# Decayed linear attention and a gated feed-forward layer with sandwich normalisation

A Trainium2 kernel in raw Bass, and a series of changes to it. Each change is traced through the code, then its result is given.

The tokens are cut into units of `TOK` = 256, each made of `T` = 2 tiles of 128. Each engine first runs `ahead(k)` for `LEAD` = 14 units, which normalises the input, projects query, key and value, and spills them to DRAM; slots follow in which attention of unit `s`, output projection of unit `s - 1` and the feed-forward part of unit `s - 2` overlap. The sync queue carries most of the loads, spills and transposes, the tensor engine multiplies fp16 high and low halves into PSUM banks, the scalar engine makes the high halves and applies normalisations and SiLU, the pool engine makes many of the low halves and the inverse deviations, and the vector engine evacuates PSUM, takes the statistics and makes other low halves. Buffers such as `vv`, `p32`, `y2`, `b_s`, `b_gate` and `b_up` are reused from unit to unit. Only named semaphores with running counts order the engines and the DMAs, so every call has to be issued the number of times that its waiters count on.

## The inputs

The reference program's inputs, by name, type and shape:

~~~text
L0_attn_x: float32 [4, 1024, 512]
L0_attn_w_qkv: float32 [1536, 512]
L0_attn_b_qkv: float32 [1536]
L0_attn_w_out: float32 [512, 512]
L0_attn_b_out: float32 [512]
L0_ffn_gate_w: float32 [512, 1536]
L0_ffn_up_w: float32 [512, 1536]
L0_ffn_down_w: float32 [1536, 512]
L0_ffn_gate_scale: float32 [1536]
L0_ffn_up_scale: float32 [1536]
L0_ffn_down_scale: float32 [512]
~~~

## The kernel

This version passes the check below. Parts that the changes do not touch are left out, as marked.

~~~python
from contextlib import ExitStack
import numpy as np
import concourse.bass as bass
from concourse import mybir
F32 = mybir.dt.float32
F16 = mybir.dt.float16
U32 = mybir.dt.uint32
ALU = mybir.AluOpType
ACT = mybir.ActivationFunctionType
AX = mybir.AxisListType
P = 128
D = 512
KT = D // P
I = 1536
IT = I // P
H = 16
DH = D // H
HG = P // DH
TOK = 256
T = TOK // P
EPS = 1e-5
P_SHIFT = 20
EXPONENT = 0x7F800000
# ... lines 24 to 26 left out
LEAD = 14
STATE_SHIFT = 17
def sandwich(nc, x, w_qkv_t, b_qk, b_v, w_out_t, b_out, gate_w, up_w, down_w, gate_s, up_s, down_s,
# ... lines 30 to 35 left out
    with ExitStack() as ctx:
        def sb(name, shape, dt=F32):
            return ctx.enter_context(nc.sbuf_tensor(name, shape, dt))
        def sem(name):
            return ctx.enter_context(nc.semaphore(name))
        dram_qk = nc.dram_tensor("dram_qk", [units, 2, 2, P, KT * TOK], F16, kind="Internal").ap()
        dram_kd = nc.dram_tensor("dram_kd", [units, 2, P, KT * TOK], F16, kind="Internal").ap()
        dram_v = nc.dram_tensor("dram_v", [units, T, P, 2 * D], F16, kind="Internal").ap()
# ... lines 44 to 107 left out
        bank = [ctx.enter_context(nc.psum_tensor(f"bank{n}", [P, D], F32)) for n in range(6)]
        att = ctx.enter_context(nc.psum_tensor("att", [P, 2 * D], F32))
# ... lines 110 to 164 left out
        N_TAB, N_SCL = 3, 3
# ... lines 166 to 168 left out
                engine.wait_ge(done, count)
        def piece_in(n):
            w, k = (gate_w, up_w, down_w)[n // 4], n % 4
            if n < 8:
                return w[k * P:(k + 1) * P, :]
            return w[3 * k * P:3 * (k + 1) * P, :].rearrange("(c p) n -> p c n", p=P)
        def stage_for(n):
            return f_stage[n % 3] if n < 8 else f_stage[n % 3].rearrange("p (c n) -> p c n", n=D)
        def piece_out(n):
            if n < 8:
                return (gate_q, up_q)[n // 4][:, n % 4]
            return down_q[:, 3 * (n % 4):3 * (n % 4) + 3].rearrange("p c n -> p (c n)")
        UNIT_STEPS = {6: ((0, 0),), 7: ((0, 1),), 8: ((0, 2),), 9: ((0, 3),),
                      11: ((1, 0),), 12: ((1, 1), (1, 2)), 13: ((1, 3),)}
        def x_src(n):
            return xr[:, n % 2]
        def x_half(n):
            if n % 2:
                return hl_1[:, :]
            return p32[:, :].rearrange("p t d -> p (t d)").bitcast(F16).rearrange("p (t s d) -> p t s d", t=T, s=2)
        x_odd = xr[:, 2].rearrange("p t d -> p (t d)").bitcast(F16).rearrange("p (s k t) -> p s k t", s=2, k=KT)
        def x_mov(n):
            return x_odd if n % 2 else o_t[:, :]
        def o_mov(u):
            return o_t[:, :] if u else x1_hl[:, 1]
# ... lines 194 to 199 left out
        def v_bank(n, t):
            return b_s[t][:, :] if n < LEAD else (b_gate, b_up)[t][:, :]
        def att_out(part):
            return att[:, :].rearrange("p (h s d) -> p h s d", s=2, d=DH)[:, :, part]
        def heads(g):
# ... lines 205 to 211 left out
        last_tile = out_u[units - 1, T - 1]
        def cols(h):
            return slice(h * D // 2, (h + 1) * D // 2)
        def third(w, part, half):
            return w[:, 2 * half:2 * half + 2, part * D:(part + 1) * D]
        def strip(j):
# ... lines 218 to 225 left out
        def states(s, c):
            n = T * s + c
            return n - n // chunks
        block = ctx.enter_context(nc.Block())
        @block.sync
        def _(sp):
            def load_x(n):
                at_least(sp, x_lo_d, 2 * (n - 1))
                if n == 2:
                    sp.wait_ge(x_first_mm, 2)
                sp.dma_start(x_src(n), x_u[n]).then_inc(x_in[n % 2], 16)
            def turned(half, t):
                return half[:, :, t * P:(t + 1) * P]
            def turn_x(n):
                for t in range(T):
                    sp.wait_ge(x_lo_d, 2 * n + t + 1)
                    if t == 0:
                        at_least(sp, v_mm, 2 * (n - 1))
                    sp.dma_start_transpose(turned(x_mov(n).rearrange("p s k t -> p (s k) t"), t),
                                           x_half(n)[:, t].rearrange("p s d -> p (s d)")
                                           ).then_inc(x_turned[n % 2], 16)
# ... lines 247 to 277 left out
                                 ).then_inc(kd_spilled, 16)
            def spill_v(n):
                for t in range(T):
                    sp.wait_ge(v_lo_d, 2 * n + t + 1)
                    sp.dma_start(dram_v[n, t], vv[:, t]).then_inc(v_spilled[t], 16)
            def may_load(s):
                if s >= 2:
                    sp.wait_ge(score_mm, 8 * (s - 1))
                    sp.wait_ge(carry_mm, carries(s - 1, 0))
                    sp.wait_ge(state_mm, states(s - 1, 0))
                    sp.wait_ge(att_mm, 2 * (s - 1))
                else:
                    sp.wait_ge(wout_lo_d, 1)
                    sp.wait_ge(*((f_q_d, 12) if s else (w_lo_d, 6)))
            def load_stack(s, which, parts):
                sp.wait_ge(*((k_spilled if which else q_spilled), 32 * (s + 1)))
                for r in range(4):
                    sp.dma_start(stacks[s % 2][DH * r:DH * (r + 1), which].rearrange("d (j g) t -> d j (g t)", g=KT),
                                 dram_qk[s, which, parts[r]].rearrange("(j d) f -> d j f", d=DH)
                                 ).then_inc(stack_in[s % 2], 16)
            def load_q(s):
                for part in range(2):
                    sp.dma_start(qn[:, s % 2, part].rearrange("p k t -> p (k t)"), dram_qk[s, 0, part]
                                 ).then_inc(q_in[s % 2], 16)
            def load_v(s):
                for t in range(T):
                    sp.wait_ge(v_spilled[t], 16 * (s + 1))
                sp.dma_start(vva[s % 2], dram_v[s].rearrange("t p c -> p t c")).then_inc(v_in[s % 2], 16)
            def load_kt(s):
                sp.wait_ge(kd_spilled, 32 * (s + 1))
                sp.dma_start_transpose(kt[s % 2].rearrange("p t s d -> p t (s d)"),
                                       dram_kd[s].rearrange("s p (g t) -> (s p g) t", g=KT)).then_inc(kt_in[s % 2], 16)
            def load_unit(s, step=None):
                if step in (None, 0):
# ... lines 312 to 329 left out
            def store(v, t):
                sp.wait_ge(fin_d, 2 * v + t + 1)
                sp.dma_start(out_u[v, t], y2[:, t]).then_inc(stored[t], 16)
            def load_piece(n):
                at_least(sp, f_q_d, n - 2)
                sp.dma_start(stage_for(n), piece_in(n)).then_inc(f_in[n % 3], 16)
            def ahead(k):
                if k + 3 < units:
                    load_x(k + 3)
                if k:
                    spill_v(k - 1)
                    if 3 <= k + 2 < 12:
                        load_piece(k + 2)
                spill_q(k)
                spill_k(k)
                if k + 2 < units:
                    turn_x(k + 2)
                spill_kd(k)
                if k == 0:
                    sp.dma_start(bo[:, :], b_out).then_inc(wout_in, 16)
                    for dst, src in ((mask[:, :, :], mask_c), (decay_q[:, :], decay_q_c), (lam[:, :], lam_c)):
                        sp.dma_start(dst, src).then_inc(tab_in, 16)
            for t, landed in enumerate((x_first_in, x_in[0])):
                sp.dma_start(x_src(0)[:, t], x_u[0, :, t]).then_inc(landed, 16)
            for k in range(KT):
                sp.dma_start(w_stage[:, k], w_qkv_t[k * P:(k + 1) * P, :]).then_inc(w_in[k], 16)
            load_x(1)
            turn_x(0)
            sp.dma_start(decay_k[:, :], decay_k_c).then_inc(decay_in, 16)
            load_piece(0)
            load_x(2)
            load_piece(1)
            turn_x(1)
            load_piece(2)
            sp.dma_start(wout_stage, w_out_t.rearrange("(k p) n -> p k n", p=P)).then_inc(wout_in, 16)
            for k in range(LEAD):
                ahead(k)
                if k in UNIT_STEPS:
                    for unit, step in UNIT_STEPS[k]:
                        load_unit(unit, step)
            load_xr(0)
            spill_v(LEAD - 1)
            spill_q(LEAD)
            sp.wait_ge(score_mm, 8)
            load_unit(2, 0)
            load_unit(2, 1)
            turn_o_tile(0, 0)
# ... lines 377 to 408 left out
            sp.wait_ge(last_d, 2)
            sp.dma_start(last_tile[:, cols(1)], y2[:, 1, cols(1)]).then_inc(stored[1], 16)
            sp.wait_ge(stored[0], 16 * units)
            sp.wait_ge(stored[1], 16 * (units + 1))
        @block.scalar
        def _(act):
# ... lines 415 to 419 left out
            def x_normalise_tile(n, t):
                act.wait_ge(rs_d[LN_X], n + 2 if n else t + 1)
                normalised(LN_X, x_src(n)[:, t], x_src(n)[:, t], t).then_inc(nrm_d[LN_X], 1)
            def x_normalise(n):
                for t in range(T):
                    x_normalise_tile(n, t)
            def x_hi_tile(n, t):
                act.wait_ge(nrm_d[LN_X], 2 * n + t + 1)
                nc.scalar.copy(x_half(n)[:, t, 0], x_src(n)[:, t]).then_inc(x_hi_d, 1)
            def x_first_tile(t):
# ... lines 430 to 476 left out
            def probs_hi(s, c, half):
                if c and half == 0:
                    act.wait_ge(att_mm, 2 * s + 1)
                for g in range(2 * half, 2 * half + 2):
                    act.wait_ge(p_d, 8 * s + 4 * c + g + 1)
                    nc.scalar.copy(pr_hl[:, 0, heads(g)], by_head(p32[:, g % 2])).then_inc(p_hi_d, 1)
            def state_hi(s, c):
                if not has_state(s, c):
                    return
                n = states(s, c)
                act.wait_ge(state_u, n + 1)
                if has_carry(s, c):
                    act.wait_ge(carry_mm, carries(s, c) + 1)
                if n == 0:
                    act.wait_ge(state_0, 1)
                for j in range(HG):
                    ins = nc.scalar.activation(state_hl[strip(j), 0, :, strip(j)], state[strip(j)], ACT.Copy,
                                               scale=2.0 ** -STATE_SHIFT)
                ins.then_inc(state_hi_d, 1)
# ... lines 496 to 503 left out
            def o_hi(s):
                for c in range(T):
                    o_hi_tile(s, c)
            def y_normalise(u, t):
                act.wait_ge(rs_d[LN_Y], 2 * u + t + 1)
                normalised(LN_Y, y32[:, t], y32[:, t], t).then_inc(nrm_d[LN_Y], 1)
            def x1_hi(u, t):
                act.wait_ge(rs_d[LN_X1], 2 * u + t + 1)
                act.wait_ge(o_turned[t], 16 * (u + 1))
                normalised(LN_X1, y32[:, t], xr[:, u % 3, t], t).then_inc(nrm_d[LN_X1], 1)
                normalised(LN_X1, hl_1[:, t, 0], xr[:, u % 3, t], t).then_inc(x1_hi_d, 1)
            def y2_normalise(v, t):
                act.wait_ge(rs_d[LN_Y2], 2 * v + t + 1)
                normalised(LN_Y2, y2[:, t], y2[:, t], t).then_inc(nrm_d[LN_Y2], 1)
            def silu(v, i):
                act.wait_ge(gate_mm, 6 * v + i + 1)
                if i:
                    act.wait_ge(h_d, 6 * v + i)
                for j in range(2):
                    ins = nc.scalar.activation(sil[:, j], b_gate[:, j * TOK:(j + 1) * TOK], ACT.Silu,
                                               scale=gs_t[:, 2 * i + j:2 * i + j + 1])
                ins.then_inc(silu_d, 1)
            def h_hi(v, i):
                act.wait_ge(h_d, 6 * v + i + 1)
                nc.scalar.copy(h_hl[:, 0, 2 * i:2 * i + 2].rearrange("p k t -> p (k t)"),
                               h32[:, i % 2]).then_inc(h_hi_d, 1)
# ... lines 530 to 541 left out
            act.dma_start(us_t[:, :], up_s).then_inc(scl_in, 16)
            act.dma_start(ds_t[:, :], down_s).then_inc(scl_in, 16)
            act.wait_ge(w_scale_d, 1)
            for part in (1, 2, 0):
# ... lines 546 to 550 left out
            def ahead(k):
                if k:
                    v_hi(k - 1)
                q_hi(k, 0)
                q_hi(k, 1)
                k_hi(k, 2)
                if k + 2 < units:
                    x_normalise(k + 2)
                k_hi(k, 3)
                if k + 2 < units:
                    x_hi(k + 2)
                kd_hi(k)
                if k == 4:
                    act.wait_ge(wout_scale_d, 1)
                    nc.scalar.activation(wout_hl[:, 0], wout_stage, ACT.Copy, scale=small[:, 18:19]
                                         ).then_inc(wout_hi_d, 1)
# ... lines 567 to 596 left out
                k_hi(n, 3)
                x1_hi(0, 0)
                probs_hi(1, 1, 0)
                x1_hi(0, 1)
                probs_hi(1, 1, 1)
                state_hi(1, 1)
                kd_hi(n)
                v_hi(n)
                o_hi(1)
            def slot(s):
                n, u, v = s + LEAD, s - 1, s - 2
                attends, projects = s < units, u < units
                silu(v, 0)
                if v == units - 1:
                    y2_normalise(v - 1, 0)
                if attends:
                    probs_hi(s, 0, 0)
                    state_hi(s, 0)
                h_hi(v, 0)
                if attends:
                    probs_hi(s, 0, 1)
                silu(v, 1)
                if v >= 1:
                    y2_normalise(v - 1, 1)
                h_hi(v, 1)
                if projects:
                    y_normalise(u, 0)
                silu(v, 2)
                if projects:
                    y_normalise(u, 1)
# ... lines 627 to 633 left out
                if attends:
                    probs_hi(s, 1, 1)
                silu(v, 4)
                if projects:
                    x1_hi(u, 1)
                h_hi(v, 4)
                silu(v, 5)
                if attends:
                    state_hi(s, 1)
                h_hi(v, 5)
                if attends:
                    o_hi(s)
                if v != units - 2:
                    y2_normalise(v, 0)
            first_slot()
            second_slot()
            for s in range(2, units + 2):
                slot(s)
            act.wait_ge(last_d, 1)
            act.dma_start(last_tile[:, cols(0)], y2[:, 1, cols(0)]).then_inc(stored[1], 16)
        @block.tensor
        def _(pe):
            def sum_rows():
                pe.wait_ge(eps_d, 3)
                pe.wait_ge(row_sum_d, 1)
                nc.tensor.matmul(b_gate[:, 0:4], ones, row_sum[:, :], start=True, stop=True).then_inc(row_sum_mm, 1)
            def spread(out, col):
                return nc.tensor.matmul(out, small[:, col:col + 1].to_broadcast([P, P]), eye, start=True, stop=True)
            def spread_w_max():
                pe.wait_ge(w_max, 1)
                spread(b_gate[:, 0:P], 5).then_inc(w_max_all, 1)
            def spread_wout_max():
                pe.wait_ge(wout_max, 1)
# ... lines 667 to 672 left out
            def turn_first(t):
                pe.wait_ge(nrm_d[LN_X], t + 1)
                for k in range(KT):
                    ins = nc.tensor.transpose(b_s[t][:, k * P:(k + 1) * P], x_src(0)[:, t, k * P:(k + 1) * P], eye)
# ... lines 677 to 722 left out
            def scores(s, c, half):
# ... lines 724 to 727 left out
                for g in range(2 * half, 2 * half + 2):
# ... lines 729 to 733 left out
                    ins.then_inc(score_mm, 1)
            def carry_and_state(s, c):
                if c == 0:
                    pe.wait_ge(kt_in[s % 2], 16 * (s // 2 + 1))
# ... lines 738 to 776 left out
            def project(u, t):
                pe.wait_ge(o_turned[t], 16 * (u + 1))
                if t == 0:
                    if u == 0:
                        pe.wait_ge(wout_lo_d, 1)
                    pe.wait_ge(o_d, 2 * u + 2)
                for k in range(KT):
# ... lines 784 to 787 left out
            def gate_up(v, i):
                if i == 0:
                    pe.wait_ge(x1_turned, 32 * (v + 1))
                    if v:
                        pe.wait_ge(y2_d, 2 * v - 1)
                    else:
                        pe.wait_ge(v_d, 2 * units)
# ... lines 795 to 818 left out
                        pe.wait_ge(h_hi_d, 6 * v + 6)
                        pe.wait_ge(h_lo_d, 6 * v + 6)
                    elif t and k == 0:
                        pe.wait_ge(h_d, 6 * v + 6)
                    for part in range(2):
                        ins = nc.tensor.matmul((b_gate, b_up)[t][:, :], h_hl[:, part, k, t * P:(t + 1) * P],
                                               down_q[:, k], start=(k == 0 and part == 0),
                                               stop=(k == IT - 1 and part == 1))
                if last == IT:
                    ins.then_inc(down_mm, 1)
            def down_by_halves(v):
                pe.wait_ge(h_d, 6 * v + 6)
                for h, b in enumerate((b_up, b_gate)):
                    if h:
                        pe.wait_ge(y2_d, 2 * v + 1)
                    for k in range(IT):
                        for part in range(2):
                            ins = nc.tensor.matmul(b[:, cols(h)], h_hl[:, part, k, P:TOK], down_q[:, k, cols(h)],
                                                   start=(k == 0 and part == 0), stop=(k == IT - 1 and part == 1))
                    ins.then_inc(down_mm, 1)
            def ahead(k):
                if k == 3:
                    spread_wout_max()
                if k:
                    project_qk(k, 0)
                    project_qk(k, 1)
                project_qk(k, 2)
                project_qk(k, 3)
                if k == 12:
                    sum_rows()
                project_v(k, 0)
                project_v(k, 1)
# ... lines 851 to 865 left out
            def second_slot():
                n = LEAD + 1
                scores(1, 0, 0)
                project_qk(n, 0)
                project_qk(n, 1)
                carry_and_state(1, 0)
                project(0, 0)
                scores(1, 0, 1)
                project(0, 1)
                project_qk(n, 2)
                project_qk(n, 3)
                attend(1, 0)
                scores(1, 1, 0)
                project_v(n, 0)
                scores(1, 1, 1)
                carry_and_state(1, 1)
                project_v(n, 1)
                attend(1, 1)
# ... lines 884 to 938 left out
        def _(pool):
            def inverse_std(ln, val, cols):
                nc.gpsimd.tensor_tensor(rstd[:, ln, 2, cols], mv[:, ln, cols, 1], eps_t[:, 0, cols],
                                        ALU.add).then_inc(ve_d[ln], 1)
# ... lines 943 to 957 left out
            def inverse_std_of(ln, u, t):
                pool.wait_ge(mv_d[ln], 2 * u + t + 1)
                at_least(pool, x1_hi_d if ln == LN_X1 else nrm_d[ln], 2 * (u - 1) + t + 1)
                inverse_std(ln, 2 * u + t + 1, slice(t, t + 1))
# ... lines 962 to 978 left out
            def kd_lo(n):
                for i in range(2):
                    kd_lo_half(n, i)
            def v_lo(n):
                for t in range(T):
                    pool.wait_ge(v_hi_d, 2 * n + t + 1)
                    halves = vv[:, t].rearrange("p (h s d) -> p h s d", h=H, s=2)
                    nc.gpsimd.tensor_tensor(halves[:, :, 1], v32[:, t].rearrange("p (h d) -> p h d", h=H),
                                            halves[:, :, 0], ALU.subtract).then_inc(v_lo_d, 1)
# ... lines 988 to 996 left out
            def probs_lo_block(s, c, g):
                pool.wait_ge(p_hi_d, 8 * s + 4 * c + g + 1)
                nc.gpsimd.tensor_tensor(pr_hl[:, 1, heads(g)], by_head(p32[:, g % 2]),
                                        pr_hl[:, 0, heads(g)], ALU.subtract).then_inc(p_lo_d, 1)
            def probs_lo(s, c, half):
                for g in range(2 * half, 2 * half + 2):
                    probs_lo_block(s, c, g)
            def residual(u, t):
                pool.wait_ge(nrm_d[LN_Y], 2 * u + t + 1)
                pool.wait_ge(xr_in[u % 3], 16 * (u // 3 + 1))
                nc.gpsimd.tensor_tensor(xr[:, u % 3, t], xr[:, u % 3, t], y32[:, t], ALU.add).then_inc(x1_d, 1)
            def x1_lo(u, t):
                pool.wait_ge(x1_hi_d, 2 * u + t + 1)
                nc.gpsimd.tensor_tensor(hl_1[:, t, 1], y32[:, t], hl_1[:, t, 0], ALU.subtract).then_inc(x1_lo_d, 1)
            def h_lo(v, i):
                pool.wait_ge(h_hi_d, 6 * v + i + 1)
                nc.gpsimd.tensor_tensor(h_hl[:, 1, 2 * i:2 * i + 2].rearrange("p k t -> p (k t)"), h32[:, i % 2],
                                        h_hl[:, 0, 2 * i:2 * i + 2].rearrange("p k t -> p (k t)"),
                                        ALU.subtract).then_inc(h_lo_d, 1)
            def last_root(val):
                nc.gpsimd.tensor_tensor(rstd[:, LN_Y2, 2, 1:2], mv[:, LN_Y2, 1:2, 1], eps_t[:, 0, 1:2],
                                        ALU.add).then_inc(ve_d[LN_Y2], 1)
                pool.wait_ge(ve_d[LN_Y2], val)
                nc.gpsimd.tensor_tensor(rstd[:, LN_Y2, 0, 1:2], rstd[:, LN_Y2, 2, 1:2], eps_t[:, 1, 1:2],
                                        ALU.pow).then_inc(pow_d[LN_Y2], 1)
            def final(v, t):
                pool.wait_ge(nrm_d[LN_Y2], 2 * v + t + 1)
                nc.gpsimd.tensor_tensor(y2[:, t], xr[:, v % 3, t], y2[:, t], ALU.add).then_inc(fin_d, 1)
            nc.gpsimd.memset(eps_t[:, 0, :], EPS).then_inc(eps_d, 1)
            nc.gpsimd.memset(eps_t[:, 1, :], -0.5).then_inc(eps_d, 1)
            nc.gpsimd.memset(ones, 1.0).then_inc(eps_d, 1)
            nc.gpsimd.memset(state_hl[:, :], 0.0).then_inc(state_0, 1)
            pool.wait_ge(eps_d, 3)
            for t in range(T):
                inverse_std_first(t)
# ... lines 1032 to 1034 left out
            def ahead(k):
                if k + 2 < units:
                    inverse_std_x(k + 2)
                if k:
                    v_lo(k - 1)
                q_lo(k, 0)
                q_lo(k, 1)
                if k + 2 < units:
                    x_lo(k + 2)
                kd_lo(k)
                if k == 12:
                    pool.wait_ge(norms_d, 2)
                    nc.gpsimd.tensor_tensor(small[:, 51:52], small[:, 50:51], eps_t[:, 1, 0:1], ALU.pow
                                            ).then_inc(root_d, 1)
            for k in range(LEAD):
                ahead(k)
            pool.wait_ge(tab_in, 16 * N_TAB)
            pool.wait_ge(row_sum_mm, 1)
            def first_slot():
                state_decay(0, 0)
# ... lines 1055 to 1065 left out
            def second_slot():
                n = LEAD + 1
                state_decay(1, 0)
                q_lo(n, 0)
                probs_lo(1, 0, 0)
                q_lo(n, 1)
                inverse_std_of(LN_Y, 0, 0)
                residual(0, 0)
                probs_lo_block(1, 0, 2)
                inverse_std_of(LN_Y, 0, 1)
                probs_lo_block(1, 0, 3)
                residual(0, 1)
                inverse_std_of(LN_X1, 0, 0)
                state_decay(1, 1)
                inverse_std_of(LN_X1, 0, 1)
                x1_lo(0, 0)
                probs_lo(1, 1, 0)
                x1_lo(0, 1)
                probs_lo(1, 1, 1)
            def slot(s):
                n, u, v = s + LEAD, s - 1, s - 2
                attends, projects = s < units, u < units
                if attends:
                    state_decay(s, 0)
                if v == 0:
                    kd_lo(units - 1)
                    v_lo(units - 1)
                if attends:
                    probs_lo(s, 0, 0)
                h_lo(v, 0)
                if v >= 1:
                    inverse_std_of(LN_Y2, v - 1, 1)
                if attends:
                    probs_lo(s, 0, 1)
                if v >= 1:
                    final(v - 1, 1)
                h_lo(v, 1)
                if projects:
                    inverse_std_of(LN_Y, u, 0)
                    inverse_std_of(LN_Y, u, 1)
                    residual(u, 0)
                    residual(u, 1)
                h_lo(v, 2)
# ... lines 1109 to 1117 left out
                if attends:
                    probs_lo(s, 1, 1)
                if projects:
                    x1_lo(u, 1)
                h_lo(v, 4)
                h_lo(v, 5)
                inverse_std_of(LN_Y2, v, 0)
                final(v, 0)
            first_slot()
            second_slot()
            for s in range(2, units + 2):
                slot(s)
            pool.wait_ge(mv_d[LN_Y2], 2 * units)
            pool.wait_ge(nrm_d[LN_Y2], 2 * units - 2)
            last_root(2 * units)
        @block.vector
        def _(dve):
            links = [0]
            def link(ins):
                links[0] += 1
                ins.then_inc(chain, 1)
                dve.wait_ge(chain, links[0])
            def col(a, n=1):
                return small[:, a:a + n]
            def power_of_two(dst, src, low, high):
                link(nc.vector.tensor_scalar(dst.bitcast(U32), src.bitcast(U32), EXPONENT, None, ALU.bitwise_and))
                link(nc.vector.tensor_scalar(dst, dst, low, high, ALU.max, ALU.min))
# ... lines 1145 to 1191 left out
            def limits():
                dve.wait_ge(wout_in, 32)
                dve.wait_ge(scl_in, 16 * N_SCL)
                nc.vector.tensor_reduce(col(21), gs_t[:, :], AX.X, ALU.max, apply_absolute_value=True)
# ... lines 1196 to 1207 left out
            def split_wout():
                dve.wait_ge(wout_hi_d, 1)
                nc.vector.scalar_tensor_tensor(out=wout_hl[:, 1], in0=wout_stage, scalar=col(18),
                                               in1=wout_hl[:, 0], op0=ALU.mult, op1=ALU.subtract
                                               ).then_inc(wout_lo_d, 1)
            def row_limit(n):
                dve.wait_ge(f_q_d, n + 1)
                ins = nc.vector.tensor_reduce(row_max[:, n:n + 1], piece_out(n), AX.X, ALU.max,
                                              apply_absolute_value=True)
                ins.then_inc(row_max_d, 1)
# ... lines 1218 to 1226 left out
            def norms():
                dve.wait_ge(row_sum_mm, 1)
                nc.vector.tensor_scalar(col(26, 4), b_gate[:, 0:4], 1.0, None, ALU.mult).then_inc(norms_d, 1)
                dve.wait_ge(norms_d, 1)
                link(nc.vector.tensor_scalar(col(24), col(26), 2.0 ** -60, None, ALU.add))
# ... lines 1232 to 1276 left out
            def v_sum(n, t):
                dve.wait_ge(v_mm, 2 * n + t + 1)
                at_least(dve, v_lo_d, 2 * (n - 1) + t + 1)
                nc.vector.tensor_tensor(v32[:, t], v_bank(n, t), bv[:, :], ALU.add).then_inc(v_d, 1)
            def masked(s, c, half):
                for g in range(2 * half, 2 * half + 2):
                    dve.wait_ge(score_mm, 8 * s + 4 * c + g + 1)
                    at_least(dve, p_lo_d, 8 * s + 4 * c + g - 1)
                    nc.vector.tensor_tensor(by_head(p32[:, g % 2]), by_head(b_s[g % 2][:, :]),
                                            mask[:, heads(g)], ALU.mult).then_inc(p_d, 1)
            def o_heads(c):
                return o32[:, c].rearrange("p (h d) -> p h d", d=DH)
            def carry_and_state(s, c):
                if has_carry(s, c):
                    dve.wait_ge(carry_mm, carries(s, c) + 1)
                    at_least(dve, o_lo_d, 2 * s)
                    nc.vector.tensor_tensor(o_heads(c), b_t[0].rearrange("p (h d) -> p h d", d=DH),
                                            over_d(decay_q[:, :]), ALU.mult).then_inc(carry_d, 1)
                if has_state(s, c):
                    n = states(s, c)
                    dve.wait_ge(state_mm, n + 1)
                    dve.wait_ge(state_dec, n + 1)
                    at_least(dve, state_lo_d, n)
                    for j in range(HG):
                        r = strip(j)
                        ins = nc.vector.tensor_tensor(
                            state[r], b_t[1][r, :].rearrange("p (g n) -> p g n", g=KT)[:, :, r],
                            state_d[r], ALU.add)
                    ins.then_inc(state_u, 1)
            def state_lo(s, c):
                if not has_state(s, c):
                    return
                dve.wait_ge(state_hi_d, states(s, c) + 1)
                for j in range(HG):
                    r = strip(j)
                    ins = nc.vector.scalar_tensor_tensor(out=state_hl[r, 1, :, r], in0=state[r],
                                                         scalar=2.0 ** -STATE_SHIFT, in1=state_hl[r, 0, :, r],
                                                         op0=ALU.mult, op1=ALU.subtract)
                ins.then_inc(state_lo_d, 1)
            def out_sum(s, c):
                n = 2 * s + c + 1
                dve.wait_ge(att_mm, n)
                if has_carry(s, c):
                    dve.wait_ge(carry_d, carries(s, c) + 1)
                    ins = nc.vector.tensor_tensor(o_heads(c), att_out(0), o_heads(c), ALU.add)
                else:
                    at_least(dve, o_lo_d, 2 * s)
                    ins = nc.vector.tensor_scalar(o_heads(c), att_out(0), 1.0, None, ALU.mult)
                ins.then_inc(o_half_d, 1)
                dve.wait_ge(o_half_d, n)
                nc.vector.tensor_tensor(o_heads(c), att_out(1), o_heads(c), ALU.add).then_inc(o_d, 1)
            def o_max(s, c):
                dve.wait_ge(o_d, 2 * s + c + 1)
                nc.vector.tensor_reduce(o_scale[:, s % 2, 0, c:c + 1], o32[:, c], AX.X, ALU.max,
                                        apply_absolute_value=True).then_inc(o_max_d, 1)
            def scale_o(s, tiles, val):
                sc = o_scale[:, s % 2, :, tiles]
                dve.wait_ge(o_max_d, 2 * s + tiles.stop)
                nc.vector.tensor_scalar(sc[:, 1].bitcast(U32), sc[:, 0].bitcast(U32), EXPONENT, None,
                                        ALU.bitwise_and).then_inc(o_exp_d, 1)
                dve.wait_ge(o_exp_d, val)
                nc.vector.tensor_scalar(sc[:, 2], sc[:, 1], 2.0 ** -60, 2.0 ** -14, ALU.max, ALU.mult
                                        ).then_inc(o_div_d, 1)
                dve.wait_ge(o_div_d, val)
                nc.vector.tensor_scalar(sc[:, 4], sc[:, 2], col(13), None, ALU.mult)
                nc.vector.reciprocal(sc[:, 3], sc[:, 2]).then_inc(o_mul_d, 1)
# ... lines 1343 to 1347 left out
            def o_lo(s):
                for c in range(T):
                    o_lo_tile(s, c)
# ... lines 1351 to 1357 left out
            def x1_moments(u, t):
                dve.wait_ge(x1_d, 2 * u + t + 1)
                moments(LN_X1, 2 * u + t + 1, xr[:, u % 3, t], t)
            def product(v, i):
                dve.wait_ge(up_mm, 6 * v + i + 1)
                dve.wait_ge(silu_d, 6 * v + i + 1)
                if i >= 2:
                    dve.wait_ge(h_lo_d, 6 * v + i - 1)
                for j in range(2):
                    ins = nc.vector.scalar_tensor_tensor(out=h32[:, i % 2, j * TOK:(j + 1) * TOK],
                                                         in0=b_up[:, j * TOK:(j + 1) * TOK],
                                                         scalar=us_t[:, 2 * i + j:2 * i + j + 1], in1=sil[:, j],
                                                         op0=ALU.mult, op1=ALU.mult)
                ins.then_inc(h_d, 1)
            def y2_scale(v, t):
                dve.wait_ge(down_mm, 2 * v + t + 1)
                at_least(dve, stored[t], 16 * v)
                nc.vector.tensor_tensor(y2[:, t], (b_gate, b_up)[t][:, :], ds_t[:, :], ALU.mult
                                        ).then_inc(y2_d, 1)
            def last_part(h):
                dve.wait_ge(down_mm, 2 * units + h)
                nc.vector.tensor_tensor(y2[:, 1, cols(h)], (b_up, b_gate)[h][:, cols(h)], ds_t[:, cols(h)], ALU.mult).then_inc(y2_d, 1)
                dve.wait_ge(y2_d, 2 * units + h)
                nc.vector.bn_stats(stats[:, LN_Y, h], y2[:, 1, cols(h)]).then_inc(bn_d[LN_Y2], 1)
            def last_tile_out():
                dve.wait_ge(bn_d[LN_Y2], 2 * units + 1)
                dve.wait_ge(rs_d[LN_Y2], 2 * units - 2)
                nc.vector.bn_aggr(mv[:, LN_Y2, 1], stats[:, LN_Y]).then_inc(mv_d[LN_Y2], 1)
                dve.wait_ge(mv_d[LN_Y2], 2 * units)
                nc.vector.tensor_scalar(y2[:, 1], y2[:, 1], mv[:, LN_Y2, 1, 0:1], None, ALU.subtract).then_inc(centred_d, 1)
                dve.wait_ge(centred_d, 1)
                dve.wait_ge(pow_d[LN_Y2], 2 * units)
                for h in range(2):
                    nc.vector.scalar_tensor_tensor(out=y2[:, 1, cols(h)], in0=y2[:, 1, cols(h)],
                                                   scalar=rstd[:, LN_Y2, 0, 1:2],
                                                   in1=xr[:, (units - 1) % 3, 1, cols(h)], op0=ALU.mult, op1=ALU.add
                                                   ).then_inc(last_d, 1)
            def y2_moments(v, t):
                dve.wait_ge(y2_d, 2 * v + t + 1)
                moments(LN_Y2, 2 * v + t + 1, y2[:, t], t)
            for t, landed in enumerate((x_first_in, x_in[0])):
# ... lines 1399 to 1401 left out
            def ahead(k):
# ... lines 1403 to 1409 left out
                if k == 3:
                    scale_wout()
                if k == 5:
                    split_wout()
                if k == 12:
                    row_sums()
                if k == LEAD - 1:
                    scale_h()
                k_lo(k, 2)
                if k < 12:
                    rounded(k)
                k_lo(k, 3)
                if 6 <= k < 12:
                    row_limit(2 * k - 12)
                    row_limit(2 * k - 11)
                if k == 12:
                    norms()
                for t in range(T):
                    v_sum(k, t)
            for k in range(LEAD):
                ahead(k)
            dve.wait_ge(tab_in, 16 * N_TAB)
            dve.wait_ge(*x_landed(units - 2))
            def first_slot():
                masked(0, 0, 0)
                carry_and_state(0, 0)
                masked(0, 0, 1)
# ... lines 1437 to 1454 left out
            def second_slot():
                n = LEAD + 1
                carry_and_state(1, 0)
                y_moments(0, 0)
                masked(1, 0, 1)
                state_lo(1, 0)
                y_moments(0, 1)
                x1_moments(0, 0)
                k_lo(n, 2)
                x1_moments(0, 1)
                k_lo(n, 3)
                masked(1, 1, 0)
                out_sum(1, 0)
                masked(1, 1, 1)
                v_sum(n, 0)
                carry_and_state(1, 1)
                v_sum(n, 1)
                o_max(1, 0)
                state_lo(1, 1)
                out_sum(1, 1)
                o_max(1, 1)
                scale_o(1, slice(0, T), 3)
                masked(2, 0, 0)
                o_lo(1)
            def slot(s):
                u, v = s - 1, s - 2
                attends, projects = s < units, u < units
                if s == 2:
                    product(v, 0)
                    carry_and_state(s, 0)
                else:
                    if attends:
                        masked(s, 0, 0)
                        carry_and_state(s, 0)
                    product(v, 0)
                    if v >= 1:
                        y2_moments(v - 1, 1)
                if attends:
                    state_lo(s, 0)
                    masked(s, 0, 1)
                product(v, 1)
                if projects:
                    y_moments(u, 0)
                    y_moments(u, 1)
                product(v, 2)
                if projects:
                    x1_moments(u, 0)
                if attends:
                    masked(s, 1, 0)
                    out_sum(s, 0)
                if projects:
                    x1_moments(u, 1)
                product(v, 3)
                if attends:
                    masked(s, 1, 1)
                    o_max(s, 0)
                product(v, 4)
                if attends:
                    carry_and_state(s, 1)
                product(v, 5)
                if attends:
                    out_sum(s, 1)
                    o_max(s, 1)
                    scale_o(s, slice(0, T), s + 2)
                    state_lo(s, 1)
                    o_lo(s)
                y2_scale(v, 0)
                if v < units - 1:
                    y2_scale(v, 1)
                y2_moments(v, 0)
            first_slot()
            second_slot()
            for s in range(2, units + 2):
                slot(s)
            dve.wait_ge(stored[1], 16 * (units - 1))
            dve.wait_ge(mv_d[LN_Y], 2 * units)
            for h in range(2):
                last_part(h)
            last_tile_out()
def constants():
    first = 2.0 ** (-2.0 ** (-(np.log2(H) - 3)))
    slopes = np.array([first ** (i + 1) for i in range(H)], dtype=np.float32)
    lam = np.exp(-slopes).astype(np.float64)
    pos = np.arange(P, dtype=np.float64)
    diff = pos[None, :] - pos[:, None]
    mask = np.where(diff[:, None, :] >= 0, lam[None, :, None] ** np.maximum(diff, 0.0)[:, None, :], 0.0)
    shift = np.ceil(np.log2(49152.0 ** 2 / (1 - lam) / 65504.0))
    def rows(a):
        return a.reshape(H // HG, HG).repeat(DH, axis=1).T
    return {
        "mask_c": mask * 2.0 ** -P_SHIFT,
# ... lines 1546 to 1550 left out
def kernel(L0_attn_x, L0_attn_w_qkv, L0_attn_b_qkv, L0_attn_w_out, L0_attn_b_out, L0_ffn_gate_w, L0_ffn_up_w,
# ... lines 1552 to 1577 left out
    for name, a in laid.items():
        a = np.ascontiguousarray(a)
        arrays[f"in_{name}"] = a
        args[name] = nc.dram_tensor(f"in_{name}", a.shape, mybir.dt.from_np(a.dtype), kind="ExternalInput").ap()
    args["out"] = nc.dram_tensor("out_x", (x.shape[0] * x.shape[1], D), F32, kind="ExternalOutput").ap()
# ... lines 1583 to 1586 left out
~~~

## The check

Each version is built for the chip and then run in the instruction-level simulator with its race detector on. The run must end, and the outputs must be finite and agree with the reference within bounds. A version can fail by a data race (a PSUM bank conflict among them), a semaphore race, a deadlock, NaN or inf, wrong values, a read of memory that it has not written, or a refusal by the build. The simulator fills memory that was never written with NaN and refuses most reads of bytes that still belong to an earlier tile.

## Change 1, to the kernel above

~~~diff
--- before.py
+++ after.py
@@ -356,12 +356,11 @@
             load_x(1)
             turn_x(0)
             sp.dma_start(decay_k[:, :], decay_k_c).then_inc(decay_in, 16)
-            load_piece(0)
+            for n in range(3):
+                load_piece(n)
             load_x(2)
-            load_piece(1)
+            sp.dma_start(wout_stage, w_out_t.rearrange("(k p) n -> p k n", p=P)).then_inc(wout_in, 16)
             turn_x(1)
-            load_piece(2)
-            sp.dma_start(wout_stage, w_out_t.rearrange("(k p) n -> p k n", p=P)).then_inc(wout_in, 16)
             for k in range(LEAD):
                 ahead(k)
                 if k in UNIT_STEPS:
@@ -606,11 +605,12 @@
             def slot(s):
                 n, u, v = s + LEAD, s - 1, s - 2
                 attends, projects = s < units, u < units
+                if attends:
+                    probs_hi(s, 0, 0)
                 silu(v, 0)
                 if v == units - 1:
                     y2_normalise(v - 1, 0)
                 if attends:
-                    probs_hi(s, 0, 0)
                     state_hi(s, 0)
                 h_hi(v, 0)
                 if attends:
@@ -828,12 +828,10 @@
                     ins.then_inc(down_mm, 1)
             def down_by_halves(v):
                 pe.wait_ge(h_d, 6 * v + 6)
-                for h, b in enumerate((b_up, b_gate)):
-                    if h:
-                        pe.wait_ge(y2_d, 2 * v + 1)
+                for h in range(2):
                     for k in range(IT):
                         for part in range(2):
-                            ins = nc.tensor.matmul(b[:, cols(h)], h_hl[:, part, k, P:TOK], down_q[:, k, cols(h)],
+                            ins = nc.tensor.matmul(b_up[:, cols(h)], h_hl[:, part, k, P:TOK], down_q[:, k, cols(h)],
                                                    start=(k == 0 and part == 0), stop=(k == IT - 1 and part == 1))
                     ins.then_inc(down_mm, 1)
             def ahead(k):
@@ -1087,12 +1085,12 @@
                 attends, projects = s < units, u < units
                 if attends:
                     state_decay(s, 0)
+                if attends:
+                    probs_lo(s, 0, 0)
+                h_lo(v, 0)
                 if v == 0:
                     kd_lo(units - 1)
                     v_lo(units - 1)
-                if attends:
-                    probs_lo(s, 0, 0)
-                h_lo(v, 0)
                 if v >= 1:
                     inverse_std_of(LN_Y2, v - 1, 1)
                 if attends:
@@ -1376,7 +1374,7 @@
                                         ).then_inc(y2_d, 1)
             def last_part(h):
                 dve.wait_ge(down_mm, 2 * units + h)
-                nc.vector.tensor_tensor(y2[:, 1, cols(h)], (b_up, b_gate)[h][:, cols(h)], ds_t[:, cols(h)], ALU.mult).then_inc(y2_d, 1)
+                nc.vector.tensor_tensor(y2[:, 1, cols(h)], b_up[:, cols(h)], ds_t[:, cols(h)], ALU.mult).then_inc(y2_d, 1)
                 dve.wait_ge(y2_d, 2 * units + h)
                 nc.vector.bn_stats(stats[:, LN_Y, h], y2[:, 1, cols(h)]).then_inc(bn_d[LN_Y2], 1)
             def last_tile_out():
@@ -1419,9 +1417,8 @@
                 if k < 12:
                     rounded(k)
                 k_lo(k, 3)
-                if 6 <= k < 12:
-                    row_limit(2 * k - 12)
-                    row_limit(2 * k - 11)
+                if k < 12:
+                    row_limit(k)
                 if k == 12:
                     norms()
                 for t in range(T):
@@ -1469,26 +1466,21 @@
                 v_sum(n, 0)
                 carry_and_state(1, 1)
                 v_sum(n, 1)
+                state_lo(1, 1)
                 o_max(1, 0)
-                state_lo(1, 1)
                 out_sum(1, 1)
                 o_max(1, 1)
                 scale_o(1, slice(0, T), 3)
-                masked(2, 0, 0)
                 o_lo(1)
             def slot(s):
                 u, v = s - 1, s - 2
                 attends, projects = s < units, u < units
-                if s == 2:
-                    product(v, 0)
+                if attends:
+                    masked(s, 0, 0)
                     carry_and_state(s, 0)
-                else:
-                    if attends:
-                        masked(s, 0, 0)
-                        carry_and_state(s, 0)
-                    product(v, 0)
-                    if v >= 1:
-                        y2_moments(v - 1, 1)
+                product(v, 0)
+                if v >= 1:
+                    y2_moments(v - 1, 1)
                 if attends:
                     state_lo(s, 0)
                     masked(s, 0, 1)
@@ -1500,8 +1492,8 @@
                 if projects:
                     x1_moments(u, 0)
                 if attends:
+                    out_sum(s, 0)
                     masked(s, 1, 0)
-                    out_sum(s, 0)
                 if projects:
                     x1_moments(u, 1)
                 product(v, 3)
~~~

The change reorders early loads and slot work on several engines, runs one `row_limit` per step, and puts both halves of the last down product in `b_up` without the `y2_d` wait. Two things are to be checked: whether matmuls into `b_up[:, cols(1)]` are kept apart from `last_part(0)`'s read of that bank, and whether `out_sum(s, 0)`'s `att_mm` count is reachable before `masked(s, 1, 0)`.

`down_by_halves` now writes `b_up[:, cols(h)]` for both values of `h`, with nothing between the halves. The last matmul of the first half lifts `down_mm` to `2 * units`, and the tensor queue goes straight on with IT * 2 = 24 matmuls into `b_up[:, cols(1)]`. `last_part(0)` is released by `dve.wait_ge(down_mm, 2 * units)` and reads `b_up[:, cols(0)]`. Columns 0 to 255 and 256 to 511 of fp32 lie in one 2 KiB bank, on the same 128 partitions. The Trainium skill's PSUM page has two engines on one bank and quadrant collide even where their columns are disjoint. The vector queue knows only that the first half is done, so its read is unordered against the second half's writes, a fault on the chip too.

`out_sum(s, 0)` waits for `att_mm` at `2 * s + 1`, the count of chunk 0. Its probabilities come from `masked(s, 0, 0)` and `masked(s, 0, 1)`, both still ahead of it, and `probs_hi` asks for that same count before it takes any block of chunk 1. That place is in order; the bank decides.

Verdict: it fails with a data race.

Result: the version failed with a data race.

~~~text
PsumBankConflict: PSUM bank conflict (core 0): DVE READ(bank1) and the earlier PE WRITE(bank1) both use PSUM bank 1, partitions 0-31, and nothing orders them: the earlier instruction is PE instruction #8411 and engine DVE is only synchronized with PE instructions through #8391. Two engines may not access one 2048-byte PSUM bank within the same 32-partition quadrant at the same time, reads included and whether or not their bytes overlap (here partitions 0-127 on PE and 0-127 on DVE): the bank is one single-ported RAM per partition and the hardware does not arbitrate. On trn2 the NEFF runs to completion and NRT reports TRAINIUM_NC_ERROR_TYPE_PSUM_COLLISION (NRT_EXEC_COMPLETED_WITH_ERR, code 1004), a colliding read can return corrupted data and a colliding Activation or DVE write is mostly dropped; measured for every pairing of a PE write, an Activation read or write and a DVE read or write in one block, clean across quadrants and across banks. Order the two with a semaphore wait, or put them on different banks. (neuron-cc's scheduler fences such pairs, in a pass concourse does not run; Tile serializes the accesses to each PSUM bank.)
[cut]
~~~

## Change 2, to the kernel above

~~~diff
--- before.py
+++ after.py
@@ -1093,6 +1093,9 @@
                 if attends:
                     probs_lo(s, 0, 0)
                 h_lo(v, 0)
+                if v == 0:
+                    kd_lo(units - 1)
+                    v_lo(units - 1)
                 if v >= 1:
                     inverse_std_of(LN_Y2, v - 1, 1)
                 if attends:
@@ -1127,9 +1130,8 @@
             second_slot()
             for s in range(2, units + 2):
                 slot(s)
-            pool.wait_ge(mv_d[LN_Y2], 2 * units)
-            pool.wait_ge(nrm_d[LN_Y2], 2 * units - 2)
-            last_root(2 * units)
+            inverse_std_of(LN_Y2, units - 1, 1)
+            final(units - 1, 1)
         @block.vector
         def _(dve):
             links = [0]
~~~

The change adds `kd_lo(units - 1)` and `v_lo(units - 1)` after `h_lo(v, 0)` when `v == 0`, keeping the earlier calls, and ends the pool stream with `inverse_std_of` and `final` instead of `last_root`. Two things are to be checked: whether `nrm_d[LN_Y2]` reaches the `2 * units` that `final(units - 1, 1)` awaits, and whether the second `v_lo` writes `vv` clear of `spill_v`'s read.

`final(units - 1, 1)` waits for `nrm_d[LN_Y2]` at `2 * v + t + 1`, which is `2 * units`. The printed scalar calls normalise tile 0 of every unit once and, through `y2_normalise(v - 1, 1)`, tile 1 of units 0 to `units - 2`. That makes `2 * units - 1` increments; the last tile is normalised by the vector queue in `last_tile_out`. The pool queue would stand one short, but only at the end of its stream.

In `slot(2)`, where `v == 0`, `kd_lo(units - 1)` runs at the head and again after `h_lo(v, 0)`, with the same argument and hence the same waits. The first call has to be admitted before `spill_kd(units - 1)` sends its output, so those waits reach only the previous spills, `kd_spilled` at `32 * (units - 1)`. The second call passes on that count while the new spill may be reading the buffer. `probs_lo` and `h_lo` in between wait for `p_hi_d` and `h_hi_d`.

`v_lo` repeats the fault: it waits for `v_hi_d` alone and rewrites `vv[:, t]` under `spill_v`. The key buffer comes first.

Verdict: it fails with a data race.

Result: the version failed with a data race.

~~~text
RaceCondition: Single-core race (core 0)
WRITE(kd_hl) without proper synchronization with prior op READ(kd_hl) that updates kd_spilled to 512, but this WRITE only waited on kd_spilled >= 480. The prior op is SDMA packets on HWDGE queue of SP (qSPDynamicHW) engines 0,1,2,3,4,5,6,7,8,9,10,11,12,13,14,15 (#242 on engine 0).
Prior Instruction I-477 :  SP DMACopy out=[dt.float16@dram_kd_set+4063232:[[1024, 128], [1, 1024]]] in=[dt.float16@kd_hl_set+1024:[[2048, 128], [1, 1024]]] queue=qSPDynamicHW mode=Copy oob_is_err=True cce_op=AluOpType.bypass single_packet=False ant_dge_precooked=True  update:S[kd_spilled]+=16
[cut]
~~~

## Change 3, to the kernel above

This one passes the check and is taken as given; some later changes start from it.

~~~diff
--- before.py
+++ after.py
@@ -356,12 +356,11 @@
             load_x(1)
             turn_x(0)
             sp.dma_start(decay_k[:, :], decay_k_c).then_inc(decay_in, 16)
-            load_piece(0)
+            for n in range(3):
+                load_piece(n)
             load_x(2)
-            load_piece(1)
+            sp.dma_start(wout_stage, w_out_t.rearrange("(k p) n -> p k n", p=P)).then_inc(wout_in, 16)
             turn_x(1)
-            load_piece(2)
-            sp.dma_start(wout_stage, w_out_t.rearrange("(k p) n -> p k n", p=P)).then_inc(wout_in, 16)
             for k in range(LEAD):
                 ahead(k)
                 if k in UNIT_STEPS:
@@ -606,11 +605,12 @@
             def slot(s):
                 n, u, v = s + LEAD, s - 1, s - 2
                 attends, projects = s < units, u < units
+                if attends:
+                    probs_hi(s, 0, 0)
                 silu(v, 0)
                 if v == units - 1:
                     y2_normalise(v - 1, 0)
                 if attends:
-                    probs_hi(s, 0, 0)
                     state_hi(s, 0)
                 h_hi(v, 0)
                 if attends:
@@ -1087,12 +1087,12 @@
                 attends, projects = s < units, u < units
                 if attends:
                     state_decay(s, 0)
+                if attends:
+                    probs_lo(s, 0, 0)
+                h_lo(v, 0)
                 if v == 0:
                     kd_lo(units - 1)
                     v_lo(units - 1)
-                if attends:
-                    probs_lo(s, 0, 0)
-                h_lo(v, 0)
                 if v >= 1:
                     inverse_std_of(LN_Y2, v - 1, 1)
                 if attends:
@@ -1419,9 +1419,8 @@
                 if k < 12:
                     rounded(k)
                 k_lo(k, 3)
-                if 6 <= k < 12:
-                    row_limit(2 * k - 12)
-                    row_limit(2 * k - 11)
+                if k < 12:
+                    row_limit(k)
                 if k == 12:
                     norms()
                 for t in range(T):
@@ -1469,26 +1468,21 @@
                 v_sum(n, 0)
                 carry_and_state(1, 1)
                 v_sum(n, 1)
+                state_lo(1, 1)
                 o_max(1, 0)
-                state_lo(1, 1)
                 out_sum(1, 1)
                 o_max(1, 1)
                 scale_o(1, slice(0, T), 3)
-                masked(2, 0, 0)
                 o_lo(1)
             def slot(s):
                 u, v = s - 1, s - 2
                 attends, projects = s < units, u < units
-                if s == 2:
-                    product(v, 0)
+                if attends:
+                    masked(s, 0, 0)
                     carry_and_state(s, 0)
-                else:
-                    if attends:
-                        masked(s, 0, 0)
-                        carry_and_state(s, 0)
-                    product(v, 0)
-                    if v >= 1:
-                        y2_moments(v - 1, 1)
+                product(v, 0)
+                if v >= 1:
+                    y2_moments(v - 1, 1)
                 if attends:
                     state_lo(s, 0)
                     masked(s, 0, 1)
@@ -1500,8 +1494,8 @@
                 if projects:
                     x1_moments(u, 0)
                 if attends:
+                    out_sum(s, 0)
                     masked(s, 1, 0)
-                    out_sum(s, 0)
                 if projects:
                     x1_moments(u, 1)
                 product(v, 3)
~~~

## Change 4, on top of change 3

~~~diff
--- before.py
+++ after.py
@@ -643,8 +643,7 @@
                 h_hi(v, 5)
                 if attends:
                     o_hi(s)
-                if v != units - 2:
-                    y2_normalise(v, 0)
+                y2_normalise(v, 0)
             first_slot()
             second_slot()
             for s in range(2, units + 2):
~~~

The change makes `y2_normalise(v, 0)` at the end of the scalar `slot` unconditional and leaves the `y2_normalise(v - 1, 0)` under `v == units - 1` in place. Two things are to be checked: whether tile 0 of unit `units - 2` in `y2` is normalised exactly once, and whether each `nrm_d[LN_Y2]` count still stands for the tile that its waiters, such as `final`, expect.

The scalar `slot` now ends with `y2_normalise(v, 0)` for every `v`, so the slot with `v` = `units - 2` = 14 normalises tile 0 of unit 14. The next slot takes `if v == units - 1:` and calls `y2_normalise(v - 1, 0)`, the same tile. Both calls wait for `rs_d[LN_Y2]` at 29 and work in place, `normalised(LN_Y2, y2[:, t], y2[:, t], t)`.

Between them stands `silu(15, 0)`, whose wait is `gate_mm` at 91. No wait names the `nrm_d[LN_Y2]` of the first pass, so the second reads `y2[:, 0]` unordered behind a write of its own engine. Queue position does not settle this: the Trainium skill's ScalarE page has back-to-back ACTIVATEs overlapping by about 93 ns. With the write landed, the tile would still be normalised twice.

As for counts, `final(14, 0)` awaits 29 and `final(14, 1)` awaits 30. The second pass adds the 30 ahead of `y2_normalise(14, 1)`, which releases `final(14, 1)` on an unnormalised tile. That fault follows the second pass's completion, so its unordered read is met first.

Verdict: it fails with a data race.

Result: the version failed with a data race.

~~~text
RaceCondition: Single-core race (core 0)
READ(w_pool) without proper synchronization with prior op WRITE(w_pool) which is Activation instruction #971, but this READ is only synchronized with Activation instructions through #970.
Prior Instruction I-3011 : ACT Activation wait:S[rs_d3]>=29 out=[dt.float32@w_pool_set+3584:[[6144, 128], [1, 512]]] in=[dt.float32@w_pool_set+3584:[[6144, 128], [1, 512]], dt.float32@rstd_set+20:[[24, 128], [1, 1]], dt.float32@rstd_set+18:[[24, 128], [1, 1]], 0] func=ActivationFunctionType.Identity  update:S[nrm_d3]++1
[cut]
~~~

## Change 5, to the kernel above

~~~diff
--- before.py
+++ after.py
@@ -606,11 +606,10 @@
             def slot(s):
                 n, u, v = s + LEAD, s - 1, s - 2
                 attends, projects = s < units, u < units
+                if attends:
+                    probs_hi(s, 0, 0)
                 silu(v, 0)
-                if v == units - 1:
-                    y2_normalise(v - 1, 0)
-                if attends:
-                    probs_hi(s, 0, 0)
+                if attends:
                     state_hi(s, 0)
                 h_hi(v, 0)
                 if attends:
@@ -643,8 +642,7 @@
                 h_hi(v, 5)
                 if attends:
                     o_hi(s)
-                if v != units - 2:
-                    y2_normalise(v, 0)
+                y2_normalise(v, 0)
             first_slot()
             second_slot()
             for s in range(2, units + 2):
~~~

The change puts `probs_hi(s, 0, 0)` ahead of `silu(v, 0)`, removes the deferred `y2_normalise(v - 1, 0)`, and calls `y2_normalise(v, 0)` at every slot's end. Two things are to be checked: whether the `p_d` counts for `probs_hi(s, 0, 0)` are reachable before `silu(v, 0)` runs, and whether `rs_d[LN_Y2]` for `y2_normalise(units - 2, 0)` is reachable without later scalar work.

`probs_hi(s, 0, 0)` waits for `p_d` at `8 * s + 1` and `8 * s + 2`, added by `masked(s, 0, 0)`. The untouched vector queue issues that call in `second_slot` for s = 2 and at the head of `slot` for later units, each time ahead of `product(v, 0)`, which takes `silu_d`. The `p_lo_d` counts it needs belong to unit `s - 1`, whose `probs_hi` blocks stand earlier on the scalar queue. `gate_up(v, 1)` may not overwrite `b_up` before `product(v, 0)` has read it, and the kernel above runs to its end with `masked(s, 0, 0)` ahead of that product, so the scores stand ahead of `gate_up(v, 1)` on the tensor queue. `silu(v, 0)` is not needed for `p_d`. The writes to `pr_hl` still come behind `o_hi(s - 1)`, which takes values that `out_sum(s - 1, 1)` makes after `att_mm` has reached `2 * s`, so the previous unit's probabilities have been read.

For v = `units - 2` = 14, `y2_normalise(v, 0)` waits for `rs_d[LN_Y2]` at 29. Pool's `inverse_std_of(LN_Y2, v, 0)` asks for `nrm_d` at 27, from the previous scalar slot, and `mv_d` at 29, from `y2_moments(14, 0)`. That follows `down_mm` 30, for which `h_hi(14, 5)` is already issued. With the deferred call gone, tile 0 is normalised once as count 29, and tile 1 follows as 30.

Verdict: it passes the check.

Result: the version passed the check.

## Change 6, on top of change 3

~~~diff
--- before.py
+++ after.py
@@ -1376,7 +1376,7 @@
                                         ).then_inc(y2_d, 1)
             def last_part(h):
                 dve.wait_ge(down_mm, 2 * units + h)
-                nc.vector.tensor_tensor(y2[:, 1, cols(h)], (b_up, b_gate)[h][:, cols(h)], ds_t[:, cols(h)], ALU.mult).then_inc(y2_d, 1)
+                nc.vector.tensor_tensor(y2[:, 1, cols(h)], b_up[:, cols(h)], ds_t[:, cols(h)], ALU.mult).then_inc(y2_d, 1)
                 dve.wait_ge(y2_d, 2 * units + h)
                 nc.vector.bn_stats(stats[:, LN_Y, h], y2[:, 1, cols(h)]).then_inc(bn_d[LN_Y2], 1)
             def last_tile_out():
~~~

The change makes `last_part` read both column halves from `b_up`, where it previously read the second half from `b_gate`; `down_by_halves` is untouched. Two things are to be checked: whether `b_up[:, cols(1)]` holds the last tile's down product when `last_part(1)` reads it, and whether the `down_mm` and `y2_d` waits order the tensor engine's writes against the reads in each bank.

`down_by_halves` runs `for h, b in enumerate((b_up, b_gate)):`, so the last tile's first half goes to `b_up[:, cols(0)]`, columns 0 to 255, and its second half to `b_gate[:, cols(1)]`, columns 256 to 511. `last_part(1)` now reads `b_up[:, cols(1)]`. Those columns carry the up product of the last `gate_up` step, the part that `product` reads as `b_up[:, j * TOK:(j + 1) * TOK]` with j = 1. The first half's `start=True` does not remove it: the Trainium skill's PSUM page says such a matmul clears written bits over the bank, not data.

The waits are sound. `last_part(0)` waits for `down_mm` at `2 * units` and `last_part(1)` for one more, while the tensor queue enters `b_gate` only after `y2_d` at `2 * v + 1`. During the second half the vector engine reads `b_up`, a different bank.

So the order holds, but the wrong bank is read. `y2[:, 1, cols(1)]` becomes an old up product times `ds_t`, finite but unrelated. `bn_aggr` merges both halves, so mean and deviation are wrong too, across all 512 columns of the last 128 tokens.

Verdict: it gives wrong values.

Result: the version gave wrong values.

~~~text
output 0 (4, 1024, 512): relative error 8.838e-02 (under 2e-2 is asked for); farthest at (3, 951, 260): -1.1931991577148438 for 5.5738725662231445
~~~
